# A change to a kernel

A Trainium2 kernel in raw Bass. Each change is traced through the code before it is run; then its result is given, and at the end why.

## The inputs

From the reference program:

~~~python
kernel_name = 'mk_lm_tower_d1_tok_ids512_r4_09cfe0'
~~~

The reference program's inputs, by name, type and shape:

~~~text
x: int32 [16, 256]
L0_tok_W: float32 [128, 50257]
L0_tok_b: float32 [128]
L0_attn_omega: float32 [128]
L0_attn_log_gamma: float32 [128]
L0_attn_dt: float32 []
L0_attn_W_psi: float32 [256, 128]
L0_attn_b_psi: float32 [256]
L0_attn_W_phi: float32 [256, 128]
L0_attn_b_phi: float32 [256]
L0_attn_W_bs: float32 [128, 128]
L0_attn_b_bs: float32 [128]
L0_attn_W_btx: float32 [128, 128]
L0_attn_b_btx: float32 [128]
L0_attn_W_bth: float32 [128, 256]
L0_attn_b_bth: float32 [128]
L0_attn_w_gate: float32 [1, 128]
L0_attn_b_gate: float32 [1]
L0_attn_tau: float32 [1]
L0_attn_beta: float32 [1]
L0_attn_mimo_w: float32 [16, 8, 8]
L0_attn_band_idx: int32 [4, 32]
L0_ffn_Ws: float32 [128, 8]
L0_ffn_bs: float32 [8]
L0_ffn_W1: float32 [8, 128, 512]
L0_ffn_b1: float32 [8, 512]
L0_ffn_W2: float32 [8, 512, 128]
L0_ffn_b2: float32 [8, 128]
~~~

## The kernel

This version passes the check below. Parts that the changes do not touch are left out, as marked.

~~~python
from contextlib import ExitStack
import numpy as np
import concourse.bass as bass
from concourse import mybir
ALU = mybir.AluOpType
ACT = mybir.ActivationFunctionType
AX = mybir.AxisListType
F32 = mybir.dt.float32
I32 = mybir.dt.int32
BF16 = mybir.dt.bfloat16
P = 128
BATCH, SEQ, D = 16, 256, 128
T = BATCH * SEQ
TILES = T // P
GT = 4
GN = GT * P
GB = GN // SEQ
G = T // GN
BANDS = 4
BW = D // BANDS
E = 8
F = 512
FC = F // P
REGION = T + P
DUMMY = E * REGION
SLOTS = TILES + E
RC = D + 4
DEPTH = 4
LN_EPS = 1e-5
NORM_EPS2 = 1e-24
TWO_PI = 2.0 * np.pi
PI_A = 6.28125
PI_B = float(np.float32(TWO_PI - PI_A))
PI_C = float(TWO_PI - PI_A - PI_B)
ROUND = 12582912.0
NSUM_W = BANDS + 1
NPROD = 8
NROW = (NPROD + 2) * NSUM_W
W_PSI, W_PHI, W_BS, W_BTX, W_BTH, W_GATE, W_MIMO, W_PHIN = 0, 2, 4, 5, 6, 8, 9, 10
NW = 12
(C_BPSI, C_BPHI, C_BBS, C_BBTX, C_BBTH, C_OMEGA, C_LGAM, C_DT, C_BGATE, C_TAU, C_BETA) = (0, 2, 4, 5, 6, 7, 8, 9, 10, 11, 12)
NC = 13
K_ADT, K_NR, K_R, K_NBG, K_BT, K_TINV, K_BETA, K_RL, K_T = range(9)
def lm_tower(nc, ids, emb, emb_b, wcat, vecs, band, gate_ws, gate_bs, w1, b1, w2, b2, out):
    sorted_rows = nc.dram_tensor("sorted_rows", [DUMMY + P, RC], F32, kind="Internal").ap()
    out_rows = out.rearrange("b l d -> (b l) d")
    with ExitStack() as ctx:
        def sb(name, shape, dt=F32):
            return ctx.enter_context(nc.sbuf_tensor(name, shape, dt))
        def sem(name):
            return ctx.enter_context(nc.semaphore(name))
        bank = [ctx.enter_context(nc.psum_tensor(f"bank{i}", [P, 512], F32)) for i in range(8)]
        idx = sb("idx", [P, TILES], I32)
        embb = sb("embb", [P, D])
        W = sb("W", [P, NW, P])
        bth_neg = sb("bth_neg", [P, P])
        eps1 = sb("eps1", [P, 1])
        vec = sb("vec", [P, NC])
        gws = sb("gws", [P, E])
        gbs = sb("gbs", [P, E])
# ... lines 61 to 63 left out
        b2s = sb("b2s", [P, E, D])
        kv = sb("kv", [P, 9])
        ident = sb("ident", [P, P])
        upper = sb("upper", [P, P])
        ones = sb("ones", [P, P])
# ... lines 69 to 71 left out
        iota_t = sb("iota_t", [P, SEQ])
        tab = sb("tab", [P, 3, SEQ])
        decay = sb("decay", [P, 2 * GB, SEQ])
        selz = sb("selz", [P, 3, 3 * BANDS])
        selw = sb("selw", [P, 2 * NROW - NSUM_W])
        sel5 = selw[:, NROW - NSUM_W:NROW]
        selT = sb("selT", [3 * BANDS, 2, P])
        mimoC = sb("mimoC", [3 * BANDS, P])
        wq = sb("wq", [P, NROW])
        bq = sb("bq", [P, 2, BANDS])
# ... lines 82 to 94 left out
        rot = sb("rot", [P, 4, GN])
        ang = rot[:, 0, :].rearrange("p (a t) -> p a t", a=2)
        psi = sb("psi", [P, 2, 2, GN])
        gate = sb("gate", [P, 2, GN])
# ... lines 99 to 104 left out
        spun = sb("spun", [P, 4, GN])
        hpad = sb("hpad", [P, 2 * GB, SEQ + 2])
        fir = sb("fir", [P, 2, GN])
        rnd = fir[:, :, 0:SEQ]
        H = sb("H", [P, 3, 2, GN])
# ... lines 110 to 145 left out
        names = (
            "idx_in embb_in vecs_in setup_in weights_in gathered0 gathered1 "
            "pads_made iotas_made consts_made angles_made lgam_exp decay_log tables_made sel_made sel_turned setup_made "
            "biased z_stats z_var z_seed z_factors xn_made h_made xn_turned xT_made "
            "psi_proj psi_read gate_proj gate_exp gate_made bs_proj bs_read sp1_made w1_made spun_made "
            "bth_proj bth_read sp2_made w2_made H_made hsq_made phi_proj prod_made "
# ... lines 152 to 158 left out
        S = {n: sem(n) for n in names}
        class Steps:
            def __init__(self, eng, name):
                self.eng, self.sem, self.n = eng, S[name], 0
            def go(self, ins):
                self.n += 1
                ins.then_inc(self.sem, 1)
            def wait(self):
                self.eng.wait_ge(self.sem, self.n)
            def __call__(self, ins):
                self.go(ins)
                self.wait()
        def wait(eng, name, n):
            if n > 0:
                eng.wait_ge(S[name], min(n, G))
        def bc(ap, axis, shape):
            return ap.unsqueeze(axis).broadcast_to(shape)
        def newton(step, eng, y, v, t):
            step(eng.tensor_tensor(t, y, y, ALU.mult))
            step(eng.tensor_tensor(t, t, v, ALU.mult))
            step(eng.tensor_scalar(t, t, -0.5, 1.5, ALU.mult, ALU.add))
            step(eng.tensor_tensor(y, y, t, ALU.mult))
        def tiles(buf, g):
            return buf[:, g * GT:(g + 1) * GT]
        def at(buf, i):
            if isinstance(i, int):
                return buf[:, i, :]
            return buf[:, bass.ds(i, 1), :].rearrange("p a b -> p (a b)")
        def expert(eng, t):
            return eng.value_load(plan[0:1, t:t + 1], min_val=0, max_val=E - 1)
        def pipeline(stages):
            for t in range(-2, SLOTS + 4):
                for lead, stage in stages:
                    if 0 <= t + lead < SLOTS:
                        stage(t + lead, (t + lead) % 2)
# ... lines 194 to 196 left out
        def _(sp):
            sp.dma_start(idx[:, :], ids).then_inc(S["idx_in"], 16)
            sp.dma_start(embb[:, :], emb_b).then_inc(S["embb_in"], 16)
            sp.dma_start(vec[:, :], vecs).then_inc(S["vecs_in"], 16)
            sp.dma_start(bandi[:, :], band).then_inc(S["vecs_in"], 16)
            sp.dma_start(W[:, :, :], wcat).then_inc(S["setup_in"], 16)
            sp.dma_start(gws[:, :], gate_ws).then_inc(S["setup_in"], 16)
            sp.dma_start(gbs[:, :], gate_bs).then_inc(S["setup_in"], 16)
            for g, (to, src) in enumerate(((w1s, w1), (w2s, w2), (b1s, b1), (b2s, b2))):
                sp.wait_ge(S["H_made"], g + 1)
                sp.dma_start(to[:, :, :], src).then_inc(S["weights_in"], 16)
            sp.wait_ge(S["pads_made"], 1)
            sp.dma_start(sorted_rows[DUMMY:DUMMY + P, :], padrow[:, :]).then_inc(S["padded"], 16)
            sp.wait_ge(S["pads_planned"], 1)
            for e in range(E):
                r = sp.value_load(plan[0:1, 2 * SLOTS + e:2 * SLOTS + e + 1], min_val=0, max_val=DUMMY - P)
                sp.dma_start(sorted_rows[bass.ds(r, P), :], padrow[:, :]).then_inc(S["padded"], 16)
            sp.wait_ge(S["plan_made"], 1)
            sp.wait_ge(S["padded"], 16 * (E + 1))
            for k in range(3):
                sp.wait_ge(S[f"scattered{k}"], 16 * GT * len(range(k, G, 3)))
            def load(t, k):
                r = sp.value_load(plan[0:1, bass.ds(SLOTS + t, 1)], min_val=0, max_val=DUMMY)
                sp.dma_start(at(xr, t), sorted_rows[bass.ds(r, P), :]).then_inc(S[f"rows_in{k}"], 16)
            for k in range(DEPTH):
                load(k, k)
            with sp.Fori(DEPTH, SLOTS - DEPTH + 1, DEPTH) as t:
                for k in range(DEPTH):
                    sp.wait_ge(S[f"rows_in{k}"], (16 // DEPTH) * t)
                    load(t + k, k)
            for k in range(2):
                sp.wait_ge(S[f"put{k}"], 16 * SLOTS // 2)
        @block.gpsimd
        def _(pool):
            step = Steps(pool, "pool_steps")
            tt, ts = pool.tensor_tensor, pool.tensor_scalar
            pool.wait_ge(S["idx_in"], 16)
            def gather(g):
                for t in range(g * GT, (g + 1) * GT):
                    pool.indirect_dma_start(
                        out=feat[:, t, :], out_offset=None, in_=emb,
                        in_offset=bass.IndirectOffsetOnAxis(ap=idx[:, t:t + 1], axis=0),
                    ).then_inc(S[f"gathered{g % 2}"], 16)
            gather(0)
            kw = dict(allow_small_or_imprecise_dtypes=True)
            step(pool.memset(eps1[:, :], LN_EPS))
            step(pool.memset(ones[:, :], 1.0))
            step(pool.iota(iota_p[:, :], pattern=[[0, 1]], base=0, channel_multiplier=1, **kw))
            step(pool.memset(ident[:, :], 0.0))
            step(pool.memset(selz[:, :, :], 0.0))
            step(pool.memset(selw[:, :], 0.0))
            step(pool.memset(wq[:, :], 0.0))
            step(pool.memset(sel5[:, BANDS:], 1.0))
            step(pool.affine_select(out=ident[:, :], in_=ident[:, :], compare_op=ALU.not_equal, fill=1.0,
                                    base=0, pattern=[[-1, P]], channel_multiplier=1))
            pool.iota(iota_t[:, :], pattern=[[1, SEQ]], base=0, channel_multiplier=0, **kw)\
                .then_inc(S["iotas_made"], 1)
            gather(1)
            def bias(g):
                pool.wait_ge(S[f"gathered{g % 2}"], 16 * GT * (g // 2 + 1))
                tt(tiles(feat, g), tiles(feat, g), bc(embb[:, :], 1, [P, GT, D]), ALU.add).then_inc(S["biased"], 1)
            mean = lambda g: mvz[:, g % 2, :, 0]
            var = lambda g: mvz[:, g % 2, :, 1]
            za, zv, zy, zt = (zs[:, k, :, :] for k in range(4))
            def z_squares(g):
                pool.wait_ge(S["z_stats"], g + 1)
                step(tt(za[:, 0, :], mean(g), mean(g), ALU.mult))
                step(tt(za[:, 0, :], za[:, 0, :], var(g), ALU.add))
                step(ts(zv[:, 0, :], za[:, 0, :], float(D), NORM_EPS2, ALU.mult, ALU.max))
                step(ts(zv[:, 1, :], zv[:, 0, :], LN_EPS, 0.0, ALU.mult, ALU.add))
                tt(zv[:, 1, :], zv[:, 1, :], var(g), ALU.add).then_inc(S["z_var"], 1)
            def z_factors(g):
                p = g % 2
                pool.wait_ge(S["z_seed"], g + 1)
                newton(step, pool, zy, zv, zt)
                if g >= 2:
                    pool.wait_ge(S["h_made"], g - 1)
                step(tt(za[:, 1, :], mean(g), zy[:, 1, :], ALU.mult))
                step(ts(zout[:, p, 2, :], za[:, 1, :], -1.0, 0.0, ALU.mult, ALU.add))
                pool.tensor_copy(zout[:, p, 0:2, :], zy).then_inc(S["z_factors"], 1)
            full = [P, GT, 2, BANDS]
            B = lambda k: bt_[:, k, :, :, :]
# ... lines 279 to 286 left out
            def bands_a(g):
                pool.wait_ge(S["stats_copied"], g + 1)
                if g == 0:
                    pool.wait_ge(S["setup_made"], 1)
                step.go(ts(m, st[:, :, 0:2, BANDS], 1.0 / D, 0.0, ALU.mult, ALU.add))
                step(ts(v, st[:, :, 2:4, BANDS], 1.0 / D, 0.0, ALU.mult, ALU.add))
# ... lines 293 to 317 left out
                ts(vm, a2, 1e-30, None, ALU.max).then_inc(S["a_var"], 1)
                step.go(ts(at_, a2, kv[:, K_TINV:K_TINV + 1], None, ALU.mult))
                step.go(tt(al, al, rB, ALU.mult))
                step(tt(dens, d[:, :, 0, :], d[:, :, 1, :], ALU.add))
                step.go(ts(al, al, float(BANDS) / BW, 0.0, ALU.mult, ALU.add))
                step.go(ts(dens, dens, kv[:, K_BETA:K_BETA + 1], None, ALU.mult))
                pool.wait_ge(S["a_seed"], g + 1)
                newton(step, pool, ab, vm, t4)
# ... lines 326 to 345 left out
                    pool.wait_ge(S["t12_turned"], g)
                step.go(ts(t12[:, :, BANDS:2 * BANDS], fn[:, :, 1, :], -1.0, 0.0, ALU.mult, ALU.add))
                step(tt(fn[:, :, 0, :], fn[:, :, 0, :], dens, ALU.add))
                step.go(ts(t12[:, :, 0:BANDS], fn[:, :, 0, :], 1.0, 0.0, ALU.mult, ALU.add))
                step(tt(mf, fn, mB, ALU.mult))
                tt(t12[:, :, 2 * BANDS:], mf[:, :, 1, :], mf[:, :, 0, :], ALU.subtract).then_inc(S["t12_made"], 1)
            def scatter(g):
                p = g % 2
                pool.wait_ge(S["pos_made"], g + 1)
                for j in range(GT):
                    pool.indirect_dma_start(
                        out=sorted_rows, out_offset=bass.IndirectOffsetOnAxis(ap=posi[:, g % 3, j:j + 1], axis=0),
                        in_=row[:, g % 3, j, :], in_offset=None,
                    ).then_inc(S[f"scattered{g % 3}"], 16)
            def next_gather(g):
                pool.wait_ge(S[f"gathered{g % 2}"], 16 * GT * (g // 2))
                gather(g)
            z_squares(0)
            next_gather(2)
            step(pool.memset(decay[:, :, :], 1.0))
            pool.memset(decay[:, :, 0:1], 0.0).then_inc(S["consts_made"], 1)
            z_factors(0)
            z_squares(1)
            step(pool.memset(hpad[:, :, :], 0.0))
            z_factors(1)
            step(pool.memset(upper[:, :], 1.0))
            step(pool.affine_select(out=upper[:, :], in_=upper[:, :], compare_op=ALU.is_gt, fill=0.0,
                                    base=0, pattern=[[1, P]], channel_multiplier=-1))
            step(pool.tensor_copy(upper16[:, :], upper[:, :]))
            step(pool.tensor_copy(ones16[:, :], ones[:, :]))
            step(pool.iota(iota_s[:, :], pattern=[[1, SLOTS]], base=0, channel_multiplier=0, **kw))
            step(pool.iota(tokid[:, :], pattern=[[P, TILES]], base=0, channel_multiplier=1, **kw))
            step(pool.iota(expb[:, :], pattern=[[REGION, E]], base=0, channel_multiplier=0, **kw))
            step(pool.iota(eights[:, :], pattern=[[-1, E]], base=E, channel_multiplier=0, **kw))
            step(pool.memset(base[:, 0, :], 0.0))
            step(pool.memset(padrow[:, :], 0.0))
            pool.memset(padrow[:, D + 3:D + 4], float(T)).then_inc(S["pads_made"], 1)
            z_squares(2)
            z_factors(2)
            next_gather(3)
            for i in range(G + 1):
                if 0 <= i - 2 < G:
# ... lines 388 to 394 left out
                if i + 4 < G:
                    next_gather(i + 4)
                if i + 3 < G:
                    z_squares(i + 3)
                    z_factors(i + 3)
            bands_a(G - 1)
            bands_b(G - 1)
# ... lines 402 to 411 left out
        def _(act):
            A = act.activation
            step = Steps(act, "act_steps")
            def seed(v, y, asked, done, g, bias=0.0):
                act.wait_ge(S[asked], g + 1)
                step(A(y, v, ACT.Ln, bias=bias))
                A(y, y, ACT.Exp, scale=-0.5).then_inc(S[done], 1)
            def z_seed(g):
                seed(zs[:, 1, :, :], zs[:, 2, :, :], "z_var", "z_seed", g)
            def z_rows(g):
                p = g % 2
                act.wait_ge(S["z_factors"], g + 1)
                wait(act, "xn_turned", g)
                f = tiles(feat, g)
                for j in range(GT):
                    last = A(xn[:, j, :], f[:, j, :], ACT.Identity, bias=zout[:, p, 2, j:j + 1],
                             scale=zout[:, p, 1, j:j + 1])
                    if j < GT - 1:
                        step.go(last)
                last.then_inc(S["xn_made"], 1)
                act.wait_ge(S["xn_made"], g + 1)
                step.wait()
                for j in range(GT):
                    last = A(f[:, j, :], f[:, j, :], ACT.Identity, scale=zout[:, p, 0, j:j + 1])
                    if j < GT - 1:
                        step.go(last)
                last.then_inc(S["h_made"], 1)
            def x2_rows(g):
                p = g % 3
                act.wait_ge(S["row_made"], g + 1)
                wait(act, "x2_turned", g)
                for j in range(GT):
                    last = A(x2[:, j, :], row[:, p, j, 0:D], ACT.Identity, bias=row[:, p, j, D + 1:D + 2],
                             scale=row[:, p, j, D:D + 1])
                    if j < GT - 1:
                        step.go(last)
                last.then_inc(S["x2_made"], 1)
            act.wait_ge(S["vecs_in"], 32)
            A(kv[:, K_T:K_T + 1], vec[:, C_LGAM:C_LGAM + 1], ACT.Exp).then_inc(S["lgam_exp"], 1)
            act.wait_ge(S["decay_log"], 1)
            A(kv[:, K_R:K_R + 1], kv[:, K_RL:K_RL + 1], ACT.Exp).then_inc(S["tables_made"], 1)
            act.wait_ge(S["angles_made"], 1)
            A(tab[:, 0:2, :], ang[:, :, :], ACT.Sin).then_inc(S["tables_made"], 1)
            A(tab[:, 2, :], ang[:, 0, :], ACT.Sin).then_inc(S["tables_made"], 1)
            def xT_copy(g):
                act.wait_ge(S["xn_turned"], g + 1)
                wait(act, "stats_sum", g - 3)
                A(xT[:, g % 4, :], bank[6][:, :], ACT.Copy).then_inc(S["xT_made"], 1)
            def gate_exp(g):
                act.wait_ge(S["gate_proj"], g + 1)
                wait(act, "mixed_turned", g - 3)
                if g == 0:
                    act.wait_ge(S["setup_made"], 1)
                A(ga[:, :], bank[2][:, :], ACT.Exp, bias=kv[:, K_NBG:K_NBG + 1], scale=-1.0)\
                    .then_inc(S["gate_exp"], 1)
            def gate_rest(g):
                p = g % 2
                act.wait_ge(S["gate_exp"], g + 1)
                if g >= 2:
                    act.wait_ge(S["w2_made"], g - 1)
                step(A(gate[:, p, :], ga[:, :], ACT.Ln, bias=1.0))
                A(gate[:, p, :], gate[:, p, :], ACT.Exp, scale=-1.0).then_inc(S["gate_made"], 1)
            def softplus(g, k, proj, read, used, done, x, bias):
                act.wait_ge(S[proj], g + 1)
                if g >= 1:
                    act.wait_ge(S[used], g)
                step.go(A(sp_l[:, k, :], x[:, :], ACT.Abs, bias=bias))
                A(sp_m[:, k, :], x[:, :], ACT.Relu, bias=bias).then_inc(S[read], 1)
                step.wait()
                step(A(sp_l[:, k, :], sp_l[:, k, :], ACT.Exp, scale=-1.0))
                act.wait_ge(S[read], g + 1)
                A(sp_l[:, k, :], sp_l[:, k, :], ACT.Ln, bias=1.0).then_inc(S[done], 1)
            def exps4(g):
                act.wait_ge(S["logits4"], g + 1)
                A(e4[:, 1, :, :], e4[:, 0, :, :], ACT.Exp).then_inc(S["exps4"], 1)
                act.wait_ge(S["sum4"], g + 1)
                A(lns[:, 1, :], lns[:, 0, :], ACT.Ln).then_inc(S["lnsum4"], 1)
                act.wait_ge(S["log4"], g + 1)
                A(e4[:, 1, :, :], e4[:, 0, :, :], ACT.Exp).then_inc(S["soft4"], 1)
            def h_seed(g):
                seed(bt_[:, 1, :, :, 0], bt_[:, 2, :, :, 0], "h_var", "h_seed", g)
            def a_seed(g):
                seed(bt_[:, 16, :, 0, :], bt_[:, 14, :, 0, :], "a_var", "a_seed", g)
            def h2_seed(g):
                seed(mvd[:, :, 1], ds_[:, 1, :], "h2_stats", "h2_seed", g, bias=eps1[:, :])
            def mixed_copy(g):
                act.wait_ge(S["mixed"], g + 1)
                A(ga[:, :], bank[2][:, :], ACT.Copy).then_inc(S["mixed_copied"], 1)
            def x2T_copy(g):
                act.wait_ge(S["x2_turned"], g + 1)
                wait(act, "router_logits", g)
                A(x2T[:, :], bank[3][:, :], ACT.Copy).then_inc(S["x2T_made"], 1)
            def exps8(g):
                act.wait_ge(S["shifted8"], g + 1)
                A(ex[:, :, :], lt[:, 0, :, :], ACT.Exp).then_inc(S["exps8"], 1)
            def t12_copy(g):
                act.wait_ge(S["t12_turned"], g + 1)
                wait(act, "mixed", g)
                A(t12T[:, :], bank[7][0:3 * BANDS, :], ACT.Copy).then_inc(S["t12_copied"], 1)
            act.preload_act_table_set("natural_log_exp_and_others")
            z_seed(0)
            z_rows(0)
            xT_copy(0)
            z_seed(1)
            z_rows(1)
            xT_copy(1)
            z_seed(2)
            for i in range(G + 1):
                if 0 <= i - 2 < G:
                    h_seed(i - 2)
                if 0 <= i - 4 < G:
                    h2_seed(i - 4)
                if 0 <= i - 1 < G:
                    softplus(i - 1, 1, "bth_proj", "bth_read", "w2_made", "sp2_made", bank[6], kv[:, K_BT:K_BT + 1])
                if 0 <= i < G:
                    gate_exp(i)
                if 0 <= i - 2 < G:
                    a_seed(i - 2)
                if 0 <= i - 4 < G:
                    x2_rows(i - 4)
                if 0 <= i < G:
                    gate_rest(i)
                    softplus(i, 0, "bs_proj", "bs_read", "w1_made", "sp1_made", bank[3], vec[:, C_BBS:C_BBS + 1])
                if 0 <= i - 3 < G:
                    mixed_copy(i - 3)
# ... lines 537 to 579 left out
            h2_seed(last)
            x2_rows(last)
            x2T_copy(last)
            exps8(last)
            def gelu(t, k):
                act.wait_ge(S["hidden_b"], t + 1)
                if t >= 2:
                    act.wait_ge(S["hidden_turned"], t - 1)
                A(hg[:, k, :], hb[:, k, :], ACT.Gelu).then_inc(S["hidden_g"], 1)
            def hT_copy(t, k):
                act.wait_ge(S["hidden_turned"], t + 1)
                if t >= 2:
                    act.wait_ge(S["y_sum"], t - 1)
                A(hT[:, k, :], bank[4 + k][:, :], ACT.Copy).then_inc(S["hT_made"], 1)
            pipeline(((0, gelu), (-2, hT_copy)))
        @block.tensor
        def _(pe):
            mm = pe.matmul
            pe.wait_ge(S["sel_made"], 1)
            pe.wait_ge(S["setup_in"], 48)
            for s in range(2):
                pe.transpose(bank[0][0:3 * BANDS, s * P:(s + 1) * P], selz[:, s, :], ident[:, :])
            mm(bank[1][0:3 * BANDS, 0:P], selz[:, 2, :], W[:, W_MIMO, :], start=True, stop=True)
            for r in range(2):
                mm(bank[2][:, r * 5:r * 5 + 5], W[:, W_PHIN + r, :], sel5[:, :], start=True, stop=True)
            for r in range(2):
                last = mm(bank[3][:, r * 4:r * 4 + 4], bphib[:, r, :], sel5[:, 0:BANDS], start=True, stop=True)
            last.then_inc(S["sel_turned"], 1)
            def turn(dst, src, done):
                for j in range(GT):
                    last = pe.transpose(dst[:, j * P:(j + 1) * P], src[:, j, :], ident[:, :])
                last.then_inc(S[done], 1)
            def z_turn(g):
                pe.wait_ge(S["xn_made"], g + 1)
                wait(pe, "xT_made", g)
                wait(pe, "bth_read", g - 2)
                turn(bank[6], xn, "xn_turned")
            def psi_project(g):
                pe.wait_ge(S["xT_made"], g + 1)
                wait(pe, "psi_read", g)
                for r in range(2):
                    last = mm(bank[r][:, :], W[:, W_PSI + r, :], xT[:, g % 4, :], start=True, stop=True)
                last.then_inc(S["psi_proj"], 1)
            def mix(g):
                pe.wait_ge(S["uu_made"], g + 1)
                wait(pe, "gate_exp", g + 4)
                wait(pe, "h2_stats", g)
                for r in range(2):
                    mm(bank[2][:, :], W[:, W_MIMO, :], uu[:, r, :], start=(r == 0), stop=False)
                mm(bank[2][:, :], mimoC[:, :], t12T[:, :], start=False, stop=True).then_inc(S["mixed"], 1)
            def mix_turn(g):
                pe.wait_ge(S["mixed_copied"], g + 1)
                for j in range(GT):
                    c = slice(j * P, (j + 1) * P)
                    last = pe.transpose(bank[2][:, c], ga[:, c], ident[:, :])
                last.then_inc(S["mixed_turned"], 1)
            def x2_turn(g):
                pe.wait_ge(S["x2_made"], g + 1)
                wait(pe, "bs_read", g + 5)
                wait(pe, "pos_made", g)
                turn(bank[3], x2, "x2_turned")
            def router(g):
                pe.wait_ge(S["x2T_made"], g + 1)
                for j in range(GT):
                    last = mm(bank[3][:, j * E:(j + 1) * E], x2T[:, j * P:(j + 1) * P], gws[:, :],
                              start=True, stop=True)
                last.then_inc(S["router_logits"], 1)
            def ranks(g):
                pe.wait_ge(S["onehot_made"], g + 1)
                for j in range(GT + 1):
                    o = bank[3][:, j * E:(j + 1) * E]
                    for s in range(j):
                        last = mm(o, ones16[:, :], oh[:, s, :], start=(s == 0), stop=(s == j - 1 and j == GT))
                    if j < GT:
                        last = mm(o, upper16[:, :], oh[:, j, :], start=(j == 0), stop=True)
                last.then_inc(S["ranks_made"], 1)
            def factors_turn(g):
                pe.wait_ge(S["t12_made"], g + 1)
                wait(pe, "stats_copied", g + 2)
                for j in range(GT):
                    last = pe.transpose(bank[7][0:3 * BANDS, j * P:(j + 1) * P], t12[:, j, :], ident[:, :])
                last.then_inc(S["t12_turned"], 1)
            def spread(g):
                pe.wait_ge(S["t12_copied"], g + 1)
                wait(pe, "prod_made", g + 2)
                wait(pe, "uu_made", g)
                for r in range(2):
                    last = mm(bank[4 + r][:, :], selT[:, r, :], t12T[:, :], start=True, stop=True)
                last.then_inc(S["spread"], 1)
            z_turn(0)
            z_turn(1)
            pe.wait_ge(S["setup_made"], 1)
            psi_project(0)
            for i in range(G + 1):
                if 0 <= i - 1 < G:
                    g = i - 1
                    later = b4(bank[6][:, :])[:, :, 1:SEQ]
                    for k, w in enumerate((W[:, W_BTH, :], bth_neg[:, :], W[:, W_BTH + 1, :], W[:, W_BTH + 1, :])):
                        pe.wait_ge(S["spun_made"], 2 * g + 1 + k // 2)
                        last = mm(later, w, b4(spun[:, k, :])[:, :, 0:SEQ - 1], start=False, stop=(k == 3))
                    last.then_inc(S["bth_proj"], 1)
                if 0 <= i < G:
                    x = xT[:, i % 4, :]
                    wait(pe, "h2_stats", i - 3)
                    mm(bank[2][:, :], W[:, W_GATE, :], x, start=True, stop=True).then_inc(S["gate_proj"], 1)
                    wait(pe, "pos_made", i - 4)
                    mm(bank[3][:, :], W[:, W_BS, :], x, start=True, stop=True).then_inc(S["bs_proj"], 1)
                if 0 <= i - 1 < G:
                    g = i - 1
                    wait(pe, "uu_made", i - 2)
                    for r in range(2):
                        last = mm(bank[4 + r][:, :], W[:, W_PHI + r, :], xT[:, g % 4, :], start=True, stop=True)
                    last.then_inc(S["phi_proj"], 1)
                if 0 <= i - 3 < G:
# ... lines 694 to 696 left out
                if i + 1 < G:
                    psi_project(i + 1)
                if 0 <= i - 4 < G:
                    x2_turn(i - 4)
                    router(i - 4)
                if 0 <= i - 1 < G:
# ... lines 703 to 705 left out
                    wait(pe, "t12_copied", i - 2)
                    mm(bank[7][0:NROW, :], wq[:, :], xT[:, g % 4, :], start=True, stop=False)
                    for k in range(2):
                        o = NROW - NSUM_W * (k + 1)
                        mm(bank[7][0:NROW, :], selw[:, o:o + NROW], H[:, g % 3, k, :], start=False, stop=False)
                    pe.wait_ge(S["hsq_made"], g + 1)
                    pe.wait_ge(S["prod_made"], g + 1)
                    srcs = [hsq[:, 0, :], hsq[:, 1, :], xp[:, 0, :], xp[:, 1, :], xp[:, 2, :], xp[:, 3, :]]
                    for k, x in enumerate(srcs):
                        o = NROW - NSUM_W * (k + 3)
                        last = mm(bank[7][0:NROW, :], selw[:, o:o + NROW], x, start=False, stop=(k == len(srcs) - 1))
                    last.then_inc(S["stats_sum"], 1)
                    pe.wait_ge(S["sums_copied"], g + 1)
                    for j in range(GT):
                        last = pe.transpose(bank[7][:, j * NROW:(j + 1) * NROW], turned[:, j * P:(j + 1) * P],
                                            ident[0:NROW, 0:NROW])
                    last.then_inc(S["stats_turned"], 1)
                if 0 <= i - 4 < G:
# ... lines 724 to 728 left out
                if 0 <= i < G:
                    wait(pe, "xT_made", i + 3)
                    mm(bank[6][:, :], W[:, W_BTX, :], xT[:, i % 4, :], start=True, stop=False)
                if 0 <= i - 2 < G:
                    spread(i - 2)
# ... lines 734 to 751 left out
            def x_turn(t, k):
                pe.wait_ge(S["y2_made"], t + 1)
                if t >= 2:
                    pe.wait_ge(S["y2T_made"], t - 1)
                pe.transpose(bank[k][:, 0:P], y2[:, k, :], ident[:, :]).then_inc(S["y2_turned"], 1)
            expert_of = {}
            def up(t, k):
                e = expert_of[t] = expert(pe, t)
                pe.wait_ge(S["y2T_made"], t + 1)
                if t >= 2:
                    pe.wait_ge(S["hidden_b"], t - 1)
                mm(bank[2 + k][:, :], y2T[:, k, :], at(w1s, e), start=True, stop=True).then_inc(S["hidden"], 1)
            def h_turn(t, k):
                pe.wait_ge(S["hidden_g"], t + 1)
                if t >= 2:
                    pe.wait_ge(S["hT_made"], t - 1)
                for c in range(FC):
                    last = pe.transpose(bank[4 + k][:, c * P:(c + 1) * P], hg[:, k, c * P:(c + 1) * P], ident[:, :])
                last.then_inc(S["hidden_turned"], 1)
            def down(t, k):
                e = expert_of.pop(t)
                pe.wait_ge(S["hT_made"], t + 1)
                if t >= 2:
                    pe.wait_ge(S["y_made"], t - 1)
                for c in range(FC):
                    w = w2s[:, bass.ds(e, 1), c * D:(c + 1) * D].rearrange("p a b -> p (a b)")
                    last = mm(bank[6 + k][:, 0:D], hT[:, k, c * P:(c + 1) * P], w, start=(c == 0), stop=(c == FC - 1))
                last.then_inc(S["y_sum"], 1)
            pipeline(((1, x_turn), (0, up), (-2, h_turn), (-3, down)))
        @block.vector
        def _(dve):
            step = Steps(dve, "dve_steps")
            tt, ts, stt, cp = dve.tensor_tensor, dve.tensor_scalar, dve.scalar_tensor_tensor, dve.tensor_copy
            col = lambda c: vec[:, c:c + 1]
            kc = lambda c: kv[:, c:c + 1]
            def z_stats(g):
                p = g % 2
                f = tiles(feat, g)
                if g < 3:
                    dve.wait_ge(S[f"gathered{p}"], 16 * GT * (g // 2 + 1))
                    step(tt(f, f, bc(embb[:, :], 1, [P, GT, D]), ALU.add))
                else:
                    dve.wait_ge(S["biased"], g - 2)
                if g >= 2:
                    dve.wait_ge(S["z_factors"], g - 1)
                for j in range(GT):
                    step.go(dve.bn_stats(bnz[:, p, j, :], f[:, j, :]))
                step.wait()
                for j in range(GT):
                    last = dve.bn_aggr(mvz[:, p, j, :], bnz[:, p, j, :])
                    if j < GT - 1:
                        step.go(last)
                last.then_inc(S["z_stats"], 1)
            dve.wait_ge(S["embb_in"], 16)
            z_stats(0)
            dve.wait_ge(S["vecs_in"], 32)
            dve.wait_ge(S["iotas_made"], 1)
            step(ts(kc(K_ADT), col(C_DT), -1.0, None, ALU.mult))
# ... lines 810 to 816 left out
            step.go(ts(kc(K_TINV), kc(K_TINV), 1.0 / BW, None, ALU.mult))
            dve.wait_ge(S["lgam_exp"], 1)
            step(tt(kc(K_RL), kc(K_T), kc(K_ADT), ALU.mult))
            ts(kc(K_RL), kc(K_RL), -1.0, None, ALU.mult).then_inc(S["decay_log"], 1)
            step(ts(ang[:, 1, :], iota_t[:, :], kc(K_ADT), col(C_OMEGA), ALU.mult, ALU.mult))
            step.go(cp(ang[:, 0, :], ang[:, 1, :]))
            step.go(ts(rnd[:, 0, :], ang[:, 1, :], 1.0 / TWO_PI, 0.25, ALU.mult, ALU.add))
            step.go(ts(rnd[:, 1, :], ang[:, 1, :], 1.0 / TWO_PI, None, ALU.mult))
            step.wait()
            step(ts(rnd[:, :, :], rnd[:, :, :], ROUND, None, ALU.add))
            step(ts(rnd[:, :, :], rnd[:, :, :], -ROUND, None, ALU.add))
            for part in (PI_A, PI_B, PI_C):
                step(stt(ang[:, :, :], rnd[:, :, :], -part, ang[:, :, :], ALU.mult, ALU.add))
            step(ts(ang[:, 0, :], ang[:, 0, :], np.pi / 2, None, ALU.add))
            ts(ang[:, :, :], ang[:, :, :], 3.1415925, -3.1415925, ALU.min, ALU.max).then_inc(S["angles_made"], 1)
            step(cp(bandf[:, :], bandi[:, :]))
            step(ts(bandf[:, :], bandf[:, :], iota_p[:, 0:1], None, ALU.is_equal))
            step(dve.tensor_reduce(sel5[:, 0:BANDS], bandf[:, :].rearrange("p (k w) -> p k w", k=BANDS), AX.X, ALU.add))
            for r in range(2):
                step.go(ts(bphib[:, r, :], ones[:, :], col(C_BPHI + r), None, ALU.mult))
            for s in range(3):
                step.go(cp(selz[:, s, s * BANDS:(s + 1) * BANDS], sel5[:, 0:BANDS]))
            step.wait()
            cp(kc(K_T), kc(K_BT)).then_inc(S["sel_made"], 1)
            z_stats(1)
            dve.wait_ge(S["setup_in"], 48)
            step.go(ts(bth_neg[:, :], W[:, W_BTH, :], -1.0, None, ALU.mult))
            dve.wait_ge(S["sel_turned"], 1)
            step.go(cp(selT[:, :, :], bank[0][0:3 * BANDS, 0:2 * P].rearrange("p (a b) -> p a b", a=2)))
            step.go(cp(mimoC[:, :], bank[1][0:3 * BANDS, 0:P]))
            step.go(cp(wq[:, NPROD * NSUM_W:], bank[2][:, 0:10]))
            step.go(cp(bq[:, :, :], bank[3][:, 0:8].rearrange("p (a b) -> p a b", a=2)))
            dve.wait_ge(S["tables_made"], 3)
            dve.wait_ge(S["consts_made"], 1)
            step.wait()
            step(ts(decay[:, :, :], decay[:, :, :], kc(K_R), None, ALU.mult))
            cp(kc(K_T), kc(K_R)).then_inc(S["setup_made"], 1)
            def newton_v(y, v, t):
                step(tt(t, y, y, ALU.mult))
                step(stt(t, t, -0.5, v, ALU.mult, ALU.mult))
                step(stt(y, t, 1.5, y, ALU.add, ALU.mult))
            cs = lambda k: bc(tab[:, k, :], 1, [P, GB, SEQ])
            def cs2(k):
                return bc(tab[:, k:k + 2, :], 2, [P, 2, GB, SEQ])
            def psi_turn(g):
                p = g % 2
                dve.wait_ge(S["psi_proj"], g + 1)
                step.wait()
                for k, (r, c) in enumerate(((0, 0), (1, 1), (1, 0), (0, 1))):
                    last = stt(b4(rot[:, k, :]), b4(bank[r][:, :]), col(C_BPSI + r), cs(c), ALU.add, ALU.mult)
                    if k < 3:
                        step.go(last)
                last.then_inc(S["psi_read"], 1)
                dve.wait_ge(S["psi_read"], g + 1)
                step.wait()
                step.go(tt(psi[:, p, 0, :], rot[:, 0, :], rot[:, 1, :], ALU.add))
                step(tt(psi[:, p, 1, :], rot[:, 2, :], rot[:, 3, :], ALU.subtract))
            def scan(g, k, made, w_made, dst):
                p = g % 2
                dve.wait_ge(S[made], g + 1)
# ... lines 877 to 888 left out
                for q in range(2):
                    last = tt(dst[:, 2 * q:2 * q + 2, :].rearrange("p r (b t) -> p r b t", b=GB), gs, cs2(q), ALU.mult)
                    if k == 0:
                        last.then_inc(S["spun_made"], 1)
                    else:
                        step.go(last)
            def scout(g):
                scan(g, 0, "sp1_made", "w1_made", spun)
            def main_scan(g):
                scan(g, 1, "sp2_made", "w2_made", rot)
                step.wait()
                for r in range(2):
                    step.go(tt(hpad[:, r * GB:(r + 1) * GB, 2:2 + SEQ], b4(rot[:, 2 * r, :]), b4(rot[:, 2 * r + 1, :]),
                               (ALU.subtract, ALU.add)[r]))
                step.wait()
                tap = lambda k: hpad[:, :, 2 - k:2 - k + SEQ]
                f4 = fir[:, :, :].rearrange("p r (b t) -> p (r b) t", b=GB)
                h4 = H[:, g % 3, :, :].rearrange("p r (b t) -> p (r b) t", b=GB)
# ... lines 907 to 910 left out
            def products(g):
                dve.wait_ge(S["H_made"], g + 1)
                dve.wait_ge(S["phi_proj"], g + 1)
                if g >= 1:
                    dve.wait_ge(S["stats_sum"], g)
                for k, (hr, pr) in enumerate(((0, 0), (1, 1), (0, 1), (1, 0))):
                    last = stt(xp[:, k, :], bank[4 + pr][:, :], col(C_BPHI + pr), H[:, g % 3, hr, :], ALU.add, ALU.mult)
                    if k < 3:
                        step.go(last)
                last.then_inc(S["prod_made"], 1)
            def weigh(g):
                dve.wait_ge(S["spread"], g + 1)
                if g >= 1:
                    dve.wait_ge(S["mixed"], g)
                step.go(tt(uu[:, 0, :], H[:, g % 3, 0, :], bank[4][:, :], ALU.mult))
                tt(uu[:, 1, :], H[:, g % 3, 1, :], bank[5][:, :], ALU.mult).then_inc(S["uu_made"], 1)
# ... lines 927 to 943 left out
            def residual_factors(g):
                p = g % 3
                v, y, t = (ds_[:, k, :] for k in range(3))
                dve.wait_ge(S["h2_stats"], g + 1)
                step.go(cp(row[:, p, :, D + 3:D + 4], tiles(tokid, g).unsqueeze(2)))
                step(ts(v, mvd[:, :, 1], LN_EPS, None, ALU.add))
                dve.wait_ge(S["h2_seed"], g + 1)
                newton_v(y, v, t)
                step.go(cp(row[:, p, :, D:D + 1], y.unsqueeze(2)))
                stt(row[:, p, :, D + 1:D + 2], mvd[:, :, 0:1], -1.0, y.unsqueeze(2), ALU.mult, ALU.mult)\
                    .then_inc(S["row_made"], 1)
# ... lines 955 to 965 left out
                step(dve.tensor_reduce(lm[:, 1, :], first, AX.X, ALU.max))
                tt(oh[:, :, :], first, bc(lm[:, 1, :], 2, e3), ALU.is_equal).then_inc(S["onehot_made"], 1)
            def place(g):
                p = g % 2
                e3 = [P, GT, E]
                dve.wait_ge(S["exps8"], g + 1)
                step(dve.tensor_reduce(lm[:, 2, :], ex[:, :, :], AX.X, ALU.add))
                step(dve.reciprocal(row[:, g % 3, :, D + 2:D + 3], lm[:, 2, :].unsqueeze(2)))
                a, b = pos[:, 0, :, :], pos[:, 1, :, :]
                step(tt(base[:, 1, :], base[:, 0, :], expb[:, :], ALU.add))
                dve.wait_ge(S["ranks_made"], g + 1)
                dve.wait_ge(S["onehot_made"], g + 1)
                step.go(tt(a, bank[3][:, 0:GT * E].rearrange("p (a b) -> p a b", a=GT), bc(base[:, 1, :], 1, e3), ALU.add))
                step.wait()
                step.go(tt(base[:, 0, :], base[:, 0, :], bank[3][:, GT * E:(GT + 1) * E], ALU.add))
                step(tt(b, a, oh[:, :, :], ALU.mult))
                step(dve.tensor_reduce(lm[:, 3, :], b, AX.X, ALU.add))
                cp(posi[:, g % 3, :], lm[:, 3, :]).then_inc(S["pos_made"], 1)
            z_stats(2)
            for i in range(G + 1):
                if 0 <= i < G:
                    psi_turn(i)
                if 0 <= i - 3 < G:
                    weigh(i - 3)
                if 0 <= i - 4 < G:
                    residual(i - 4)
                if 0 <= i - 5 < G:
                    place(i - 5)
                if 0 <= i - 4 < G:
                    residual_factors(i - 4)
                if 0 <= i - 1 < G:
                    main_scan(i - 1)
                    products(i - 1)
                if i + 3 < G:
                    z_stats(i + 3)
                if 0 <= i - 4 < G:
                    route(i - 4)
                if 0 <= i < G:
                    scout(i)
            last, left = G - 1, G - 2
            residual(G - 3)
# ... lines 1007 to 1022 left out
            step(tt(mp[:, 5, :], n_e, expb[:, :], ALU.add))
            cp(plan[:, 2 * SLOTS:], mp[:, 5, :]).then_inc(S["pads_planned"], 1)
            full = [P, E, TILES]
            step.go(cp(mcmp[:, :, :], bc(n_e, 2, full)))
            step.go(ts(mp[:, 4, :], expb[:, :], 0.0, 1.0, ALU.mult, ALU.add))
            step.wait()
# ... lines 1029 to 1045 left out
            step(tt(mt[:, 3, :], mt[:, 3, :], mt[:, 5, :], ALU.add))
            step.go(cp(plan[:, 0:SLOTS], mt[:, 0, :]))
            cp(plan[:, SLOTS:2 * SLOTS], mt[:, 3, :]).then_inc(S["plan_made"], 1)
            step.wait()
            dve.wait_ge(S["plan_made"], 1)
            dve.wait_ge(S["weights_in"], 64)
            def f_in(t, k):
                dve.wait_ge(S[f"rows_in{t % DEPTH}"], 16 * (t // DEPTH + 1))
                if t >= 2:
                    dve.wait_ge(S["y2_turned"], t - 1)
                ts(y2[:, k, :], at(xr, t)[:, 0:D], at(xr, t)[:, D:D + 1], at(xr, t)[:, D + 1:D + 2], ALU.mult, ALU.add)\
                    .then_inc(S["y2_made"], 1)
            def f_turned(t, k):
                dve.wait_ge(S["y2_turned"], t + 1)
                if t >= 2:
                    dve.wait_ge(S["hidden"], t - 1)
                cp(y2T[:, k, :], bank[k][:, 0:P]).then_inc(S["y2T_made"], 1)
            expert_of = {}
            def f_bias(t, k):
                e = expert_of[t] = expert(dve, t)
                dve.wait_ge(S["hidden"], t + 1)
                if t >= 2:
                    dve.wait_ge(S["hidden_g"], t - 1)
                tt(hb[:, k, :], bank[2 + k][:, :], at(b1s, e), ALU.add).then_inc(S["hidden_b"], 1)
            def f_out(t, k):
                e = expert_of.pop(t)
                dve.wait_ge(S["y_sum"], t + 1)
                if t >= 2:
                    dve.wait_ge(S[f"put{k}"], 8 * (t - k))
                tt(yb[:, k, :], bank[6 + k][:, 0:D], at(b2s, e), ALU.add).then_inc(S["y_steps"], 1)
                cp(yid[:, k, :], at(xr, t)[:, D + 3:D + 4]).then_inc(S["y_steps"], 1)
                dve.wait_ge(S["y_steps"], 2 * t + 2)
                stt(yo[:, k, :], yb[:, k, :], at(xr, t)[:, D + 2:D + 3], at(xr, t)[:, 0:D], ALU.mult, ALU.add)\
                    .then_inc(S["y_made"], 1)
            pipeline(((2, f_in), (1, f_turned), (0, f_bias), (-3, f_out)))
def kernel(x, L0_tok_W, L0_tok_b, L0_attn_omega, L0_attn_log_gamma, L0_attn_dt, L0_attn_W_psi, L0_attn_b_psi,
# ... lines 1082 to 1119 left out
    args = [nc.dram_tensor(f"in_{k}", a.shape, mybir.dt.from_np(a.dtype), kind="ExternalInput").ap()
            for k, a in arrays.items()]
    out = nc.dram_tensor("out", (BATCH, SEQ, D), F32, kind="ExternalOutput").ap()
# ... lines 1123 to 1126 left out
~~~

## The check

Each version is built for the chip and then run in the instruction-level simulator with its race detector on. The run must end, and the outputs must be finite and agree with the reference within bounds. A version can fail by a data race, a semaphore race, a deadlock, NaN or inf, wrong values, a read of memory that it has not written, or a refusal by the build. The simulator fills memory that was never written with NaN and refuses most reads of bytes that still belong to an earlier tile. The race detector takes semaphore waits and drains, with what follows from them, as order. Queue order serves between TensorE's matmuls and transposes, except in the row-tile case below; on another engine it does not order a compute instruction's write after an earlier compute instruction's read, whatever the distance. It also counts as data races, when nothing orders them, two engines on one PSUM bank and 32-partition quadrant, reads included; two matmuls from different row tiles of one tiling mode into one bank and quadrant; and two Pool instructions in which different Q7 cores both read or both write the same 16 partitions, the cores being counted from each operand's start partition. A wait on an engine's compute instruction covers its earlier compute instructions. Most reads of SBUF or PSUM bytes last written under another tensor's name are refused, padding included.

## Change 1, to the kernel above

~~~diff
--- before.py
+++ after.py
@@ -251,7 +251,6 @@
                                     base=0, pattern=[[-1, P]], channel_multiplier=1))
             pool.iota(iota_t[:, :], pattern=[[1, SEQ]], base=0, channel_multiplier=0, **kw)\
                 .then_inc(S["iotas_made"], 1)
-            gather(1)
             def bias(g):
                 pool.wait_ge(S[f"gathered{g % 2}"], 16 * GT * (g // 2 + 1))
                 tt(tiles(feat, g), tiles(feat, g), bc(embb[:, :], 1, [P, GT, D]), ALU.add).then_inc(S["biased"], 1)
@@ -361,12 +360,13 @@
                 pool.wait_ge(S[f"gathered{g % 2}"], 16 * GT * (g // 2))
                 gather(g)
             z_squares(0)
-            next_gather(2)
+            z_factors(0)
+            gather(1)
             step(pool.memset(decay[:, :, :], 1.0))
             pool.memset(decay[:, :, 0:1], 0.0).then_inc(S["consts_made"], 1)
-            z_factors(0)
+            step(pool.memset(hpad[:, :, :], 0.0))
+            next_gather(2)
             z_squares(1)
-            step(pool.memset(hpad[:, :, :], 0.0))
             z_factors(1)
             step(pool.memset(upper[:, :], 1.0))
             step(pool.affine_select(out=upper[:, :], in_=upper[:, :], compare_op=ALU.is_gt, fill=0.0,
@@ -446,13 +446,6 @@
                     if j < GT - 1:
                         step.go(last)
                 last.then_inc(S["x2_made"], 1)
-            act.wait_ge(S["vecs_in"], 32)
-            A(kv[:, K_T:K_T + 1], vec[:, C_LGAM:C_LGAM + 1], ACT.Exp).then_inc(S["lgam_exp"], 1)
-            act.wait_ge(S["decay_log"], 1)
-            A(kv[:, K_R:K_R + 1], kv[:, K_RL:K_RL + 1], ACT.Exp).then_inc(S["tables_made"], 1)
-            act.wait_ge(S["angles_made"], 1)
-            A(tab[:, 0:2, :], ang[:, :, :], ACT.Sin).then_inc(S["tables_made"], 1)
-            A(tab[:, 2, :], ang[:, 0, :], ACT.Sin).then_inc(S["tables_made"], 1)
             def xT_copy(g):
                 act.wait_ge(S["xn_turned"], g + 1)
                 wait(act, "stats_sum", g - 3)
@@ -509,9 +502,17 @@
                 wait(act, "mixed", g)
                 A(t12T[:, :], bank[7][0:3 * BANDS, :], ACT.Copy).then_inc(S["t12_copied"], 1)
             act.preload_act_table_set("natural_log_exp_and_others")
+            act.wait_ge(S["vecs_in"], 32)
+            A(kv[:, K_T:K_T + 1], vec[:, C_LGAM:C_LGAM + 1], ACT.Exp).then_inc(S["lgam_exp"], 1)
             z_seed(0)
+            act.wait_ge(S["decay_log"], 1)
+            A(kv[:, K_R:K_R + 1], kv[:, K_RL:K_RL + 1], ACT.Exp).then_inc(S["tables_made"], 1)
             z_rows(0)
+            act.wait_ge(S["angles_made"], 1)
+            A(tab[:, 0:2, :], ang[:, :, :], ACT.Sin).then_inc(S["tables_made"], 1)
+            A(tab[:, 2, :], ang[:, 0, :], ACT.Sin).then_inc(S["tables_made"], 1)
             xT_copy(0)
+            act.preload_act_table_set("natural_log_exp_and_others")
             z_seed(1)
             z_rows(1)
             xT_copy(1)
@@ -595,20 +596,20 @@
         @block.tensor
         def _(pe):
             mm = pe.matmul
+            def turn(dst, src, done):
+                for j in range(GT):
+                    last = pe.transpose(dst[:, j * P:(j + 1) * P], src[:, j, :], ident[:, :])
+                last.then_inc(S[done], 1)
             pe.wait_ge(S["sel_made"], 1)
             pe.wait_ge(S["setup_in"], 48)
             for s in range(2):
-                pe.transpose(bank[0][0:3 * BANDS, s * P:(s + 1) * P], selz[:, s, :], ident[:, :])
-            mm(bank[1][0:3 * BANDS, 0:P], selz[:, 2, :], W[:, W_MIMO, :], start=True, stop=True)
+                pe.transpose(bank[4][0:3 * BANDS, s * P:(s + 1) * P], selz[:, s, :], ident[:, :])
+            mm(bank[5][0:3 * BANDS, 0:P], selz[:, 2, :], W[:, W_MIMO, :], start=True, stop=True)
             for r in range(2):
                 mm(bank[2][:, r * 5:r * 5 + 5], W[:, W_PHIN + r, :], sel5[:, :], start=True, stop=True)
             for r in range(2):
                 last = mm(bank[3][:, r * 4:r * 4 + 4], bphib[:, r, :], sel5[:, 0:BANDS], start=True, stop=True)
             last.then_inc(S["sel_turned"], 1)
-            def turn(dst, src, done):
-                for j in range(GT):
-                    last = pe.transpose(dst[:, j * P:(j + 1) * P], src[:, j, :], ident[:, :])
-                last.then_inc(S[done], 1)
             def z_turn(g):
                 pe.wait_ge(S["xn_made"], g + 1)
                 wait(pe, "xT_made", g)
@@ -667,10 +668,11 @@
                     last = mm(bank[4 + r][:, :], selT[:, r, :], t12T[:, :], start=True, stop=True)
                 last.then_inc(S["spread"], 1)
             z_turn(0)
+            psi_project(0)
             z_turn(1)
-            pe.wait_ge(S["setup_made"], 1)
-            psi_project(0)
             for i in range(G + 1):
+                if i == 0:
+                    pe.wait_ge(S["setup_made"], 1)
                 if 0 <= i - 1 < G:
                     g = i - 1
                     later = b4(bank[6][:, :])[:, :, 1:SEQ]
@@ -838,12 +840,11 @@
                 step.go(cp(selz[:, s, s * BANDS:(s + 1) * BANDS], sel5[:, 0:BANDS]))
             step.wait()
             cp(kc(K_T), kc(K_BT)).then_inc(S["sel_made"], 1)
-            z_stats(1)
             dve.wait_ge(S["setup_in"], 48)
             step.go(ts(bth_neg[:, :], W[:, W_BTH, :], -1.0, None, ALU.mult))
             dve.wait_ge(S["sel_turned"], 1)
-            step.go(cp(selT[:, :, :], bank[0][0:3 * BANDS, 0:2 * P].rearrange("p (a b) -> p a b", a=2)))
-            step.go(cp(mimoC[:, :], bank[1][0:3 * BANDS, 0:P]))
+            step.go(cp(selT[:, :, :], bank[4][0:3 * BANDS, 0:2 * P].rearrange("p (a b) -> p a b", a=2)))
+            step.go(cp(mimoC[:, :], bank[5][0:3 * BANDS, 0:P]))
             step.go(cp(wq[:, NPROD * NSUM_W:], bank[2][:, 0:10]))
             step.go(cp(bq[:, :, :], bank[3][:, 0:8].rearrange("p (a b) -> p a b", a=2)))
             dve.wait_ge(S["tables_made"], 3)
@@ -981,10 +982,12 @@
                 step(tt(b, a, oh[:, :, :], ALU.mult))
                 step(dve.tensor_reduce(lm[:, 3, :], b, AX.X, ALU.add))
                 cp(posi[:, g % 3, :], lm[:, 3, :]).then_inc(S["pos_made"], 1)
-            z_stats(2)
+            z_stats(1)
             for i in range(G + 1):
                 if 0 <= i < G:
                     psi_turn(i)
+                if i == 0:
+                    z_stats(2)
                 if 0 <= i - 3 < G:
                     weigh(i - 3)
                 if 0 <= i - 4 < G:
~~~

### Trace

1. Hunks, in order.
 - Pool: `gather(1)` leaves its early place (feat tiles 4..7, `gathered1`).
 - Pool: the order becomes `z_squares(0)`, `z_factors(0)`, `gather(1)`, decay memsets with `consts_made`, hpad memset, `next_gather(2)`, `z_squares(1)`, `z_factors(1)`.
 - ACT: the setup Exp and Sin work moves past the first preload, `lgam_exp` ahead of `z_seed(0)` and the `tables_made` work between `z_seed(0)`, `z_rows(0)` and `xT_copy(0)`. A second preload is added after `xT_copy(0)`.
 - PE: `turn` is defined earlier. Setup results move from banks 0 and 1 to banks 4 and 5.
 - PE: `psi_project(0)` goes between the two z_turns. The `setup_made` wait moves to the head of trip i=0.
 - DVE: `z_stats(1)` leaves the setup, and the setup copies read banks 4 and 5.
 - DVE: `z_stats(1)` stands before the loop, and `z_stats(2)` runs after `psi_turn(0)`.

2. Gathers. `gather(0)` adds 4*16 = 64 to `gathered0`. `next_gather(2)` waits for 16*4*1 = 64 there, so its increments start only after the first 64. `gather(1)` brings `gathered1` to 64, and the later `next_gather(3)` waits for 64. DVE's `z_stats(1)` wait at 64 can therefore be met only by `gather(1)`. `idx_in` was awaited at the top of Pool, so the moved gather still has its indices. Its feat tiles have no earlier reader or writer. The semaphore accounting holds.

3. Could the start deadlock? G is 4096/512 = 8.
 - DVE: `z_stats(0)` needs `gathered0` 64, then `lgam_exp`. ACT gives that after `vecs_in` only, ahead of `z_seed(0)`.
 - DVE then reaches `decay_log`, `angles_made` and `sel_made` with no further ACT help, on the printed lines (810 to 816 are left out).
 - Pool: `z_squares(0)` needs `z_stats` 1 and gives `z_var` 1. ACT's `z_seed(0)` follows, and Pool's `z_factors(0)` gets `z_seed` 1.
 - ACT: the `decay_log` wait is met, `z_rows(0)` gets `z_factors` 1, and `angles_made` is met, so `tables_made` reaches 3.
 - Pool goes on without waiting to `consts_made`.
 - DVE: `sel_turned` needs only PE's setup block. With `tables_made` 3 and `consts_made` 1, `setup_made` follows.

4. Continuing. PE's `z_turn(0)` gets `xn_made` 1. ACT's `xT_copy(0)` follows its Sin work and gives `xT_made` 1, so `psi_project(0)` issues. DVE's `z_stats(1)` takes `gathered1` 64 and gives `z_stats` 2. Pool's `z_squares(1)`, ACT's `z_seed(1)`, Pool's `z_factors(1)` and ACT's `z_rows(1)` follow. PE's `z_turn(1)` takes `xn_made` 2 and `xT_made` 1, and `xT_copy(1)` frees ACT for `z_seed(2)`.
 That seed needs `z_var` 3, hence `z_stats` 3, hence DVE past `psi_turn(0)`. `psi_turn(0)` needs `psi_proj` 1, issued before PE's `z_turn(1)`. `z_stats(2)` needs `gathered0` 128 from `next_gather(2)` and `z_factors` 1. No circle appears.

5. Does `psi_project(0)` without `setup_made` race? It reads W, covered on PE by `pe.wait_ge(S["setup_in"], 48)`, and `xT[:, 0, :]`, covered by `xT_made` 1. It writes banks 0 and 1. The setup no longer uses those banks, so DVE's setup copies from banks 2 to 5 cannot meet it. DVE's bth_neg read of W is read against read. Clear.

6. Banks 4 and 5: PE writes 12 partitions in each, DVE waits `sel_turned` and reads the same ranges. The next writer is the phi projection at i=1, where `wait(pe, "uu_made", -1)` is no wait. PE has, however, passed `setup_made` at i=0. `step.wait()` precedes the decay scaling and the `setup_made` copy, so all setup reads have finished. Banks 2 and 3 are rewritten by the gate and bs projections at i=0, also after that wait. Bank 6 had no setup use. The Trainium skill's PSUM page states that two engines on one bank and quadrant collide; every such pair here has a wait between.

7. Are the rot and tab aliases safe? `ang` is `rot[:, 0, :]`, read by ACT's Sin. `psi_turn(0)` writes rot. DVE passed `dve.wait_ge(S["tables_made"], 3)` first, which covers both Sin reads and the writes of `tab`. The DVE's own uses of ang precede `angles_made`, on whose completion the Sin work depends. `rnd` lies in `fir`, next written in the later scans.

8. kv columns. ACT writes `K_T`, and DVE reads it after `lgam_exp`, then overwrites it at `sel_made`. `K_RL` is read by ACT after `decay_log`. `K_R` is read by DVE after `tables_made` 3. The relocation leaves these waits attached.

9. z buffers. `z_squares(1)` writes za and zv. Pool's `z_factors(0)` already waited for `z_seed` 1, so ACT has finished reading zv. Newton's operations are awaited steps, and the last za read is an awaited step. ACT's `z_seed(1)` overwrites zy after `z_var` 2, while the final `tensor_copy` of zy is a Pool instruction that Pool itself does not await. The awaited decay and hpad memsets follow it on Pool, and a wait on an engine's compute instruction covers its earlier compute instructions. This closes.
 For `z_stats(2)`, mvz and bnz half 0 are freed by `dve.wait_ge(S["z_factors"], 1)`: z_factors(0) follows z_squares(0), which awaited `z_stats` 1, so bn_aggr's reads are included.

10. hpad: the memset is now an awaited step before `z_squares(1)`. Its first DVE user is `main_scan(0)` at i=1. In trip 0 `z_stats(3)` waits `z_factors` 2, signalled after the memset. `main_scan` is partly left out, yet this order exists before it begins. Decay: both memsets precede `consts_made`, awaited before DVE scales it.

11. DVE's moved `z_stats(1)`: without it in the setup, which waits vanish in between? `step(tt(f, ...))` had awaited the earlier steps. After `sel_made` only bth_neg and the bank copies follow, touching separate buffers. `wq` was zeroed by Pool before `iotas_made`, which DVE awaited. The `step.wait()` before the decay scaling collects all of them. `psi_turn(0)` ends with an awaited step, so `z_stats(2)` starts clean.

12. ACT tables. Does Sin after a preload of `natural_log_exp_and_others` read a wrong table? The Trainium skill's ScalarE page says a missing function gives garbage, but that a compiler pass puts a load before every activation that needs one. The code before already used Exp followed by Sin with no explicit load for either. The new second preload restores the Ln/Exp set before `z_seed(1)`. `xT_copy(0)` uses Copy, which every set holds. The builder's internal handling of the preload is not printed, so some doubt remains.

13. Loop trips. At i=0 PE waits `setup_made`, then runs the gate and bs projections; `psi_project(1)` waits `psi_read` 1 as before. Bank 6 accumulation at i=0 waits `xT_made` 3, fed by `z_stats(2)`, which no longer depends on anything later. A middle trip (i=4) and the last (i=8) are unchanged, since both added conditions hold only at i=0. Lines in the partly hidden scan, residual and bands parts are untouched.

14. Weighing: no printed fault. The riskiest access is `psi_project(0)` ahead of `setup_made`, closed by the setup's move to banks 4 and 5 and by `setup_in` 48. The second is the Sin load between preloads. The forecast is a pass.

Verdict before the run: it passes the check (chance of passing: 85 in 100).

### Result

The version passed the check.

## Why change 1 passed

A near version failed with a data race:

~~~text
PsumBankConflict: PSUM bank conflict (core 0): PE WRITE(bank0) and the earlier DVE READ(bank0) both use PSUM bank 0, partitions 0-31, and nothing orders them: the earlier instruction is DVE instruction #41 and engine PE is only synchronized with DVE instructions through #39.
Prior Instruction I-5617 : DVE TensorCopy wait:S[sel_turned]>=1 out=[dt.float32@selT_set:[[256, 12], [1, 256]]] in=[dt.float32@bank0_set:[[512, 12], [1, 256]]]  update:S[dve_steps]++1
[cut]
~~~

From that version to this one:

~~~diff
--- before.py
+++ after.py
@@ -604,6 +604,6 @@
             pe.wait_ge(S["setup_in"], 48)
             for s in range(2):
-                pe.transpose(bank[0][0:3 * BANDS, s * P:(s + 1) * P], selz[:, s, :], ident[:, :])
-            mm(bank[1][0:3 * BANDS, 0:P], selz[:, 2, :], W[:, W_MIMO, :], start=True, stop=True)
+                pe.transpose(bank[4][0:3 * BANDS, s * P:(s + 1) * P], selz[:, s, :], ident[:, :])
+            mm(bank[5][0:3 * BANDS, 0:P], selz[:, 2, :], W[:, W_MIMO, :], start=True, stop=True)
             for r in range(2):
                 mm(bank[2][:, r * 5:r * 5 + 5], W[:, W_PHIN + r, :], sel5[:, :], start=True, stop=True)
@@ -844,6 +844,6 @@
             step.go(ts(bth_neg[:, :], W[:, W_BTH, :], -1.0, None, ALU.mult))
             dve.wait_ge(S["sel_turned"], 1)
-            step.go(cp(selT[:, :, :], bank[0][0:3 * BANDS, 0:2 * P].rearrange("p (a b) -> p a b", a=2)))
-            step.go(cp(mimoC[:, :], bank[1][0:3 * BANDS, 0:P]))
+            step.go(cp(selT[:, :, :], bank[4][0:3 * BANDS, 0:2 * P].rearrange("p (a b) -> p a b", a=2)))
+            step.go(cp(mimoC[:, :], bank[5][0:3 * BANDS, 0:P]))
             step.go(cp(wq[:, NPROD * NSUM_W:], bank[2][:, 0:10]))
             step.go(cp(bq[:, :, :], bank[3][:, 0:8].rearrange("p (a b) -> p a b", a=2)))
~~~

The likeliest break was `psi_project(0)`. The change issues it before `pe.wait_ge(S["setup_made"], 1)`, and it overwrites `bank[0]` and `bank[1]`. The waits left ahead of it on PE, `sel_made` 1, `setup_in` 48, `xn_made` 1 and `xT_made` 1, say nothing about DVE having finished its setup copies. The kernel before the change kept setup results in those two banks, and the `setup_made` wait stood ahead of `psi_project(0)`.

The version holds because the setup writes `bank[4]` and `bank[5]` and DVE copies from there. Their next PE writer is the phi projection at i=1, after the `setup_made` wait at i=0. DVE's `step.wait()` before the decay scaling puts every setup copy before that signal.

The near version differs only in those banks. Its message names the `selT` copy, DVE #41, as reading bank0 on partitions 0-31, with PE synchronized only through #39. The cut message does not name the PE write, but the first matmul of `psi_project(0)` is the only PE write to `bank[0]` between the setup transposes and the `setup_made` wait. #39 is likely the `sel_made` copy that PE awaits. The deciding rule, two engines on one bank and quadrant need an order, stands in the message and on the Trainium skill's PSUM page.

The trace in hindsight. The forecast was right. Steps 5 and 6 decided it: they saw that `psi_project(0)` lost `setup_made`, that banks 0 and 1 were no longer used by the setup, and that banks 4 and 5 are next written at i=1 after the wait. The near version's failure confirms this danger. No step's conclusion proves false here, but the "no longer" in step 13 misleads: before the change `z_stats(2)` stood ahead of the loop and depended on nothing later either, and it now also comes behind `psi_turn(0)`. Step 13's path to `xT_made` 3 rests on the left-out lines holding `z_turn(2)` and `xT_copy(2)`; step 7's remark on `fir` and step 10's on `hpad` also rest partly on left-out scan lines. The pass settles step 12's doubt about Sin between the two preloads for the simulator; the chip was not run.

To carry over. When a matmul is moved ahead of a semaphore wait, list every earlier PSUM read that the wait ordered before it, and check that the matmul's banks are free of those reads or ordered by another wait.
